# A change to a kernel

A Trainium2 kernel in raw Bass for eight cores. Each change is traced through the code before it is run; then its result is given, and at the end why.

## The inputs

From the reference program:

~~~python
kernel_name = 'mk_recurrent_d2_jaxref_r8_0ba7a1'
~~~

The reference program's inputs, by name, type and shape, before any split over the cores:

~~~text
L0_attn_x: float32 [4, 256, 512]
L0_attn_wq: float32 [512, 512]
L0_attn_wk: float32 [512, 512]
L0_attn_wv: float32 [512, 512]
L0_attn_wo: float32 [512, 512]
L0_ffn_gate_w: float32 [8, 512]
L0_ffn_gate_b: float32 [8]
L0_ffn_expert_w: float32 [8, 512, 512]
L0_ffn_expert_b: float32 [8, 512]
L1_attn_w_qkv: float32 [768, 512]
L1_attn_b_qkv: float32 [768]
L1_attn_w_dense: float32 [512, 512]
L1_attn_b_dense: float32 [512]
L1_ffn_router_w: float32 [4, 512]
L1_ffn_A: float32 [4, 16, 512]
L1_ffn_B: float32 [4, 512, 16]
~~~

## The kernel

This version passes the check below. Parts that the changes do not touch are left out, as marked.

~~~python
from collections import namedtuple
from contextlib import ExitStack
import numpy as np
import concourse.bass as bass
from concourse import mybir
from concourse.alu_op_type import AluOpType as ALU
F32 = mybir.dt.float32
F16 = mybir.dt.float16
BF16 = mybir.dt.bfloat16
U32 = mybir.dt.uint32
ACT = mybir.ActivationFunctionType
AX = mybir.AxisListType
CORES = 8
BATCH, SEQ, C = 4, 256, 512
P = 128
TILES = SEQ // P
CH = C // P
QT = (TILES, 1)
HEADS, HD = 32, 16
KV_HEADS = 8
GROUP = 4
PAIRS = GROUP // 2
GROUPS = HEADS // GROUP
# ... lines 24 to 29 left out
RANK, LORA = 16, 4
# ... lines 31 to 39 left out
LATE = W_QKV0 // 512
# ... lines 41 to 44 left out
SLOTS = 6
# ... lines 46 to 50 left out
def build(nc, a):
    ctx = ExitStack()
    with ctx:
        def sb(name, shape, dt=F32):
            return ctx.enter_context(nc.sbuf_tensor(name, shape, dt))
        def ps(name, shape, dt=F32):
# ... lines 57 to 64 left out
        bias = sb("bias", [P, 2, 512], F16)
# ... lines 66 to 101 left out
        qT1 = w_all[:, LATE + 1].rearrange("p a c (j n) -> p (a c) j n", j=PAIRS)[:, :, :, 0:P]
        qmT = sb("qmT", [P, PAIRS, SEQ], F16)
        p32 = sb("p32", [P, 4 * 512])
        rot, cosx = p32, p32[:, W_QKV1:2 * W_QKV1]
# ... lines 106 to 118 left out
        chosen = sb("chosen", [P, TILES, EXPERTS], F16)
        below = sb("below", [P, TILES, EXPERTS], F16)
# ... lines 121 to 123 left out
        first = sb("first", [P, 1], mybir.dt.int32)
# ... lines 125 to 127 left out
        chosenT = sb("chosenT", [EXPERTS, SEQ], F16)
# ... lines 129 to 134 left out
        mid = sb("mid", [P, LORA * RANK])
        mid16 = sb("mid16", [P, 2, LORA * RANK], F16)
        midT = sb("midT", [P, P], F16)
# ... lines 138 to 142 left out
        tT = psT[:, :].bitcast(F16)
        o_ps = psO[:, 0:TILES * GROUP * (HD + 1)].rearrange("p (t h v) -> p t h v", t=TILES, h=GROUP)
        both = """x_in xn bn mv var rstd xt_ps xt_hi xt_lo proj small rope v_hi v_lo qk_hi qk_lo cleared logits top top_at top_f
            attn at_ps at_hi at_lo out th gated weighed"""
        one = """const x_32 x_out w_hi w_lo ones made masks rot cosx swap flags
            mid_raw chosen chosen_T chosenT permT ranks place slot_of early first perm upper nat_hi nat_lo gather xs_hi xs_lo twice apart mine ffn_in expert mixed y_hi y_lo y_ps resid
            t1 q_t k_t s_ps s_max t2 qm_t st p32 p_hi p_lo p_lo_rest pv recip ident k_low
            r_bias r_exp r_first r_sel r_eg r_sum r_rec r_gate mid mid_hi mid_lo mid_ps midT delta v_ps final
            queries1 keys1 q_in k_in k_first k_rest p32_first off_diag q_again0 k_again0 qk_again1"""
        names = one.split() + [n + l for n in both.split() for l in "01"] + [f"staged{i}" for i in range(SLOTS + EXTRA)]
        s = {n: ctx.enter_context(nc.semaphore("s_" + n)) for n in names}
        block = ctx.enter_context(nc.Block())
        pieces, until = [], {}
        def block_of(e):
            return (e + LATE) % EXPERTS
        def weight(name, dst, src, at, width):
# ... lines 159 to 161 left out
            until[name] = len(pieces)
        def small_weight(name, dst, src):
            pieces.append((dst, src))
            until[name] = len(pieces)
        for part in range(3):
            weight(f"qkv0_{part}", w_all[:, part], a["w_qkv0"][part], 0, 512)
            if part == 0:
                small_weight("small", w_small[:], a["w_small"])
        for e in range(EXPERTS):
            weight(f"exp{e}", w_all[:, block_of(e)], a["w_exp"][e], 0, 512)
        weight("o0", w_o0, a["w_o0"], 0, C)
        small_weight("bias", bias[:], a["bias"])
        weight("kv1", w_qkv1, a["w_kv1"], 512, 256)
        weight("q1", w_qkv1, a["w_q1"], 0, 512)
        small_weight("b", w_b[:], a["w_b"])
        weight("o1", w_o1, a["w_o1"], 0, C)
        N = len(pieces)
# ... lines 179 to 183 left out
        def slot_at(n):
            if n < SLOTS:
                return slots[:, n, :]
            half, n = (late[0], n - SLOTS) if n < SLOTS + 2 else (late[1], n - SLOTS - 2)
            return half[:, SLOT * n:SLOT * (n + 1)]
# ... lines 189 to 200 left out
        E0 = until["exp0"] - 1
        HI_FIRST, HI_LAST = [E0 + k for k in (0, 1, 4, 6, 9, 11, 14, 16)], [E0 + k for k in (0, 3, 5, 8, 10, 13, 15, 17)]
        LO_FIRST, LO_LAST = [E0 - 1] + [E0 + k for k in (1, 3, 5, 8, 10, 13, 15)], HI_FIRST
        class Pieces:
            count = WHOLE
            def until(self, up_to):
                lo, self.count = self.count, max(self.count, up_to)
                return range(lo, self.count)
        def heads(x, lo, hi):
            return x[:, lo:hi].rearrange("p (h d) -> p h d", d=HD)
        def stacks(l, t, part):
            if part == 1:
                return ks0[:, t] if l == 0 else ks1[:, t]
            return qs[0][:, t] if l == 0 else qs[1][:, 0, part // 2 * HEADS // 2:(part // 2 + 1) * HEADS // 2]
        def stacked(l, part, lo, hi):
            src = heads(rot, lo, hi)
# ... lines 217 to 223 stand in the diff
            return t + 1 if l == 0 else TILES - t
        def maxima_before(n):
            return 3 * min(n, GROUPS) + 2 * max(n - GROUPS, 0)
        def score_banks(l):
            return 3 if l == 0 else 2
        start_pe = [("turn", 0, 0), ("keep_warm", 2), ("queries0", 0, 0), ("turn", 0, 1), ("queries0", 0, 1), ("queries0", 1, 0), ("small", 0), ("queries0", 1, 1),
                    ("proj", 0, 0, 1), ("proj", 0, 1, 1), ("proj", 0, 0, 2)]
        start_act = [("turn", 0, 0), ("turn", 0, 1), ("weights", 4), ("natural",), ("proj", 0, 0, 0), ("weights", 5), ("stack", 0, 0, 0), ("proj", 0, 1, 0), ("weights", 7),
                     ("stack", 0, 1, 0), ("proj", 0, 0, 1), ("stack", 0, 0, 1), ("proj", 0, 1, 1), ("again", 0, 1), ("stack", 0, 1, 1), ("again", 1, 1), ("proj", 0, 0, 2), ("weights", 8)]
# ... lines 233 to 248 stand in the diff
        def on_pe(x):
            return x[0] not in OFF_PE
        def out0_bank(t):
            return (2, 1)[t]
        def y_bank(t):
            return (4, 3)[t]
        OUT0_FIRST = (STEPS // 2, STEPS // 2)
        START_BANK = {("queries0", 0, 0): 2, ("queries0", 0, 1): 2, ("queries0", 1, 0): 4, ("queries0", 1, 1): 4, ("turn", 0, 0): 0, ("turn", 0, 1): 1, ("proj", 0, 0, 0): 2, ("proj", 0, 1, 0): 4, ("small", 0): 3, ("proj", 0, 0, 1): 5, ("proj", 0, 1, 1): 6,
                      ("proj", 0, 0, 2): 1, ("keep_warm", 2): 6}
        BETWEEN_BANK = {("turn", 1, 1): 5, ("keep_warm", 4): 0, ("proj", 1, 1, 0): 6, ("turn", 1, 0): 0, ("proj", 1, 1, 1): 1, ("proj", 1, 0, 1): 2, ("queries", 0): 5,
                        ("proj", 1, 1, 2): 6, ("keys", 0): 0, ("small", 1): 5, ("out0", 0): 2, ("out0", 1): 1, ("out0_rest", 0): 2, ("out0_rest", 1): 1,
                        ("y", 0): 4, ("y", 1): 3, ("gate", 0): 4, ("gate", 1): 3}
        def program(job, start, run0, between, run1):
            for x in start:
                job(START_BANK.get(x, 0), *x)
            run0(turns(0))
            for x in between:
                job(BETWEEN_BANK.get(x, 0), *x)
# ... lines 267 to 272 left out
        K_AT = PAIRS * SEQ
        MID_AT = K_AT + 2 * P
        def turned_queries(l):
            w = P * QT[l]
            return tT[:, 0:PAIRS * w].rearrange("p (j n) -> p j n", j=PAIRS)
        def turned_chunk(l):
            return psW[:, 0:P * TILES] if l == 0 else psT[:, K_AT // 2:K_AT // 2 + P * QT[l]]
        def queries(x, pair):
            return qT[x.group % 2][:, pair, :] if x.layer == 0 else qT1[:, x.group, pair, :]
        def keys(x, pair):
# ... lines 283 to 312 left out
        def _(sp):
            for t in range(TILES):
                sp.dma_start(x0[:, t, :], a["x"][:, t, :]).then_inc(s[f"x_in{t}"], 16)
            for i in range(N):
# ... lines 317 to 328 left out
        def _(pool):
# ... lines 330 to 344 left out
            def clear(l):
# ... lines 346 to 355 left out
            clear(0)
# ... lines 357 to 360 left out
                               pattern=[[1, P]], channel_multiplier=-1).then_inc(s["upper"], 1)
            def rms(l, t):
                pool.wait_ge(s[f"var{l}"], done(l, t))
                pool.tensor_tensor(rstd[:, t:t + 1], var_eps[:, t:t + 1], minus_half[:, t:t + 1], ALU.pow).then_inc(s[f"rstd{l}"], 1)
            def job(_, kind, *at):
                if kind == "var":
# ... lines 367 to 372 stand in the diff
                        m = number0(t, part)
                        lo, hi = 512 * m, 512 * (m + 1)
                    else:
                        m, lo, hi = PROJ1[t, part]
                    pool.wait_ge(s[f"qk_hi{l}"], m + 1)
                    dst, src, low = stacks(l, t, part), stacked(l, part, lo, hi), (2 if part == 1 else 1) * HD
                    pool.tensor_tensor(dst[..., low:low + HD], src, dst[..., 0:HD], ALU.subtract).then_inc(s[f"qk_lo{l}"], 1)
# ... lines 380 to 402 left out
            program(job, start_pool, run0, between_pool, run1)
        @block.scalar
        def _(act):
            so_far = Pieces()
            def split(up_to):
                for i in so_far.until(up_to):
                    act.wait_ge(*staged(i))
                    if i == until[f"exp{EXPERTS - 1}"]:
                        act.wait_ge(s["w_lo"], halves(SLOTS + EXTRA))
                    if i == until[f"exp{EXPERTS - LATE - 1}"]:
                        act.wait_ge(s["v_ps"], TILES)
                    dst, src = piece(i)
                    act.activation(dst[:, 0], src, ACT.Copy, scale=WS).then_inc(s["w_hi"], 1)
            def job(bank, kind, *at):
                ps = bank_of[bank]
                half = ps.bitcast(F16)
                if kind in ("weights", "high"):
                    split(*at)
                elif kind == "turn":
                    l, t = at
                    act.wait_ge(s[f"xt_ps{l}"], done(l, t))
# ... lines 424 to 428 left out
                elif kind == "proj":
                    l, t, part = at
                    if l == 0 and part < 2:
# ... lines 432 to 435 left out
                        dst2 = rot[:, 512 * m:512 * (m + 1)].rearrange("p (n two) -> p n two", two=2)
                        act.activation(dst2[:, :, 0], src2[:, :, 1], ACT.Copy, scale=rope0[:, t, 1:2])
                        act.activation(dst2[:, :, 1], src2[:, :, 0], ACT.Copy, scale=rope0[:, t, 2:3]).then_inc(s["rot"], 1)
# ... lines 439 to 441 left out
                    elif part == 1:
                        act.wait_ge(s["cosx"], PROJ1[t, part][0] + 1)
                        act.activation(vs[1][:, t, :, 0:HD], heads(ps, 128, 256), ACT.Copy, scale=OUT).then_inc(s["v_hi1"], 1)
                elif kind == "stack":
                    l, t, part = at
                    if l == 0:
                        m = number0(t, part)
                        lo, hi = 512 * m, 512 * (m + 1)
                    else:
                        m, lo, hi = PROJ1[t, part]
                    dst = stacks(l, t, part)
                    act.wait_ge(s[f"rope{l}"], m + 1)
                    act.activation(dst[..., 0:HD], stacked(l, part, lo, hi), ACT.Copy).then_inc(s[f"qk_hi{l}"], 1)
                    if l == 1:
                        j = 1 if part == 1 else 2
                        act.activation(dst[..., j * HD:(j + 1) * HD], stacked(l, part, lo, hi), ACT.Copy).then_inc(s["qk_again1"], 1)
# ... lines 458 to 474 left out
                    act.activation(y_split[:, 0, t, :], ffn[:, t, :], ACT.Copy, scale=OUT).then_inc(s["y_hi"], 1)
                elif kind == "choose" and at[0] == 1:
                    act.wait_ge(s["r_bias"], 1)
                    act.activation(r_exp[:], logits[1][:, 0, 0:LORA], ACT.Exp, bias=r_bias[:, 0:1]).then_inc(s["r_exp"], 1)
                elif kind == "gate":
# ... lines 480 to 488 stand in the diff
                    act.wait_ge(s["keys1"], at[0] + 1)
                    act.wait_ge(s["off_diag"], 1)
                    src = half.rearrange("p (h n) -> p h n", n=SEQ)[BLK:P]
                    if at[0] == 0:
                        act.activation(kT1[BLK:P, 0:2, 1, :], src[:, 0:2], ACT.Copy).then_inc(s["k_first"], 1)
                        act.activation(kT1[BLK:P, 2:4, 1, :], src[:, 2:4], ACT.Copy).then_inc(s["k_in"], 1)
                    else:
                        act.activation(kT1[BLK:P, first:first + KV_HEADS // 2, 1, :], src, ACT.Copy).then_inc(s["k_rest"], 1)
                elif kind == "mid":
                    act.wait_ge(s["mid_ps"], 1)
                    act.activation(midT[:], half[:, MID_AT:MID_AT + P], ACT.Copy).then_inc(s["midT"], 1)
                elif kind == "delta":
                    act.wait_ge(s["delta"], 1)
# ... lines 502 to 508 left out
            def turned_keys_of(x):
                if x.n > 1:
                    act.wait_ge(s["st"], x.n - 1)
                dst, src = kT[x.group % 2], tT[:, K_AT:K_AT + PAIRS * SEQ].rearrange("p (j n) -> p j n", j=PAIRS)
# ... lines 513 to 536 left out
            def chunk_hi(x):
                l, c = x.layer, x.group // 2
                act.wait_ge(s[f"at_ps{l}"], c + 1)
                act.activation(aT[l][:, 0, c, :], turned_chunk(l), ACT.Copy, scale=XS).then_inc(s[f"at_hi{l}"], 1)
            def run0(these):
                turned(these[0])
                job(4, "proj", 0, 1, 2)
                turned(these[1])
                for k in range(GROUPS):
# ... lines 546 to 548 left out
                    split(HI_FIRST[k])
# ... lines 550 to 557 left out
                    if k:
                        split(HI_LAST[k])
                split(until["bias"])
                job(0, "split_y", 0)
                split(until["q1"] - 1)
                job(0, "split_y", 1)
# ... lines 564 to 571 stand in the diff
                    if k < GROUPS:
                        with_maxima(these[k])
                    if k:
# ... lines 575 to 581 stand in the diff
            act.activation(r_bias[:], minus_half[:, 0:1], ACT.Exp)
            program(job, start_act, run0, between_act, run1)
        @block.vector
        def _(dve):
            def wait_alone(name, value):
                dve.wait_ge(s["const"], 16)
                dve.wait_ge(s[name], value)
            so_far = Pieces()
            def split(up_to):
                for i in so_far.until(up_to):
                    dst, src = piece(i)
                    dve.wait_ge(s["w_hi"], halves(i + 1))
                    dve.scalar_tensor_tensor(out=dst[:, 1], in0=src, scalar=WS, in1=dst[:, 0],
                                             op0=ALU.mult, op1=ALU.subtract).then_inc(s["w_lo"], 1)
            def norm_stats(l, t):
                dve.bn_stats(stats[:, t, :], x0[:, t, :]).then_inc(s[f"bn{l}"], 1)
            def norm_var(l, lo, hi, count):
                dve.wait_ge(s[f"bn{l}"], count)
                for t in range(lo, hi):
                    dve.bn_aggr(mv[:, t, :], stats[:, t, :]).then_inc(s[f"mv{l}"], 1)
                dve.wait_ge(s[f"mv{l}"], count)
                dve.tensor_scalar(var_eps[:, lo:hi], mv[:, lo:hi, 1], EPS, None, ALU.add).then_inc(s[f"var{l}"], 1)
            def norm_x(l, t):
                dve.wait_ge(s[f"rstd{l}"], done(l, t))
# ... lines 606 to 616 left out
            def gate_logits(ps):
                dve.wait_ge(s["small0"], 1)
                for t in range(TILES):
                    dve.scalar_tensor_tensor(out=logits[0][:, t, :], in0=ps[:, EXPERTS * t:EXPERTS * (t + 1)], scalar=OUT,
                                             in1=gate_bias, op0=ALU.mult, op1=ALU.add).then_inc(s["logits0"], 1)
            def choose():
# ... lines 623 to 628 left out
            def slots_of(ps):
# ... lines 630 to 634 left out
                dve.tensor_reduce(slot_of[:], place[:], AX.X, ALU.add).then_inc(s["slot_of"], 1)
                dve.wait_ge(s["early"], 1)
                with nc.allow_low_precision(reason="a whole number up to 8"):
                    dve.tensor_reduce(first[:], early[:], AX.X, ALU.add).then_inc(s["first"], 1)
# ... lines 639 to 642 left out
            def shares(ps):
# ... lines 644 to 647 left out
                dve.tensor_reduce(mine[:, EXPERTS:UNITS], twice[:], AX.X, ALU.add)
                dve.wait_ge(s["apart"], 1)
                dve.tensor_tensor(mine[:, 0:EXPERTS], ps[:, 0:EXPERTS], apart[:], ALU.add).then_inc(s["mine"], 1)
            def router_logits(ps):
                dve.wait_ge(s["small1"], 1)
                dve.tensor_scalar(logits[1][:, 0, 0:LORA], ps[:, 0:LORA], OUT, None, ALU.mult).then_inc(s["logits1"], 1)
                dve.tensor_copy(mid[:], ps[:, LORA:LORA + LORA * RANK]).then_inc(s["mid_raw"], 1)
            def route():
# ... lines 656 to 660 left out
                dve.scalar_tensor_tensor(out=r_sel[:], in0=iota8[:, 0:LORA], scalar=top_f[1][:, 0, 1:2], in1=r_sel[:],
                                         op0=ALU.is_equal, op1=ALU.add).then_inc(s["r_sel"], 1)
            def gates():
# ... lines 664 to 667 left out
                dve.tensor_reduce(r_sum[:], r_exp[:], AX.X, ALU.add).then_inc(s["r_sum"], 1)
# ... lines 669 to 675 left out
                each = mid[:].rearrange("p (e r) -> p e r", e=LORA)
                dve.tensor_tensor(each, each, r_gate[:].unsqueeze(2).broadcast_to([P, LORA, RANK]), ALU.mult).then_inc(s["mid"], 1)
                dve.wait_ge(s["mid"], 1)
                dve.tensor_copy(mid16[:, 0, :], mid[:]).then_inc(s["mid_hi"], 1)
                dve.wait_ge(s["mid_hi"], 1)
                dve.tensor_tensor(mid16[:, 1, :], mid[:], mid16[:, 0, :], ALU.subtract).then_inc(s["mid_lo"], 1)
# ... lines 682 to 691 left out
            def late_values(l, t, ps, lo, hi):
                dve.wait_ge(s[f"v_hi{l}"], done(l, t))
                dve.scalar_tensor_tensor(out=vs[l][:, t, :, HD + 1:VW], in0=heads(ps, lo, hi), scalar=OUT,
                                         in1=vs[l][:, t, :, 0:HD], op0=ALU.mult, op1=ALU.subtract).then_inc(s[f"v_lo{l}"], 1)
            def job(bank, kind, *at):
                ps = bank_of[bank]
                if kind == "weights":
                    split(*at)
                elif kind == "flags":
                    flags()
                elif kind == "var":
                    t, = at
                    norm_var(1, t, t + 1, done(1, t))
                elif kind == "norm1":
                    norm_x(1, *at)
                elif kind == "turn":
                    l, t = at
                    tok = slice(t * P, (t + 1) * P)
                    dve.wait_ge(s[f"xt_hi{l}"], done(l, t))
                    dve.scalar_tensor_tensor(out=xT[:, 1, :, tok], in0=ps.rearrange("p (c n) -> p c n", c=CH), scalar=XS,
                                             in1=xT[:, 0, :, tok], op0=ALU.mult, op1=ALU.subtract).then_inc(s[f"xt_lo{l}"], 1)
# ... lines 713 to 718 left out
                elif kind == "chosen":
                    shares(ps[:, SEL_AT:SEL_AT + TILES * EXPERTS])
                    half = ps.bitcast(F16)
                    dve.wait_ge(s["chosen_T"], 1)
                    dve.tensor_scalar(permT[:], half[:, 0:TILES * SEQ].rearrange("p (t n) -> p t n", t=TILES), XS * WS, None, ALU.mult).then_inc(s["permT"], 1)
                    dve.tensor_scalar(chosenT[:], half[0:EXPERTS, TILES * SEQ:(TILES + 1) * SEQ], XS, None, ALU.mult).then_inc(s["chosenT"], 1)
# ... lines 725 to 729 left out
                elif kind == "small":
                    (gate_logits, router_logits)[at[0]](ps)
                elif kind == "choose":
                    (choose, route)[at[0]]()
# ... lines 734 to 744 left out
                elif kind == "gates":
                    gates()
                elif kind == "proj":
                    l, t, part = at
                    if l == 0 and part < 2:
                        m = number0(t, part)
                        dst = rot[:, 512 * m:512 * (m + 1)]
                        dve.wait_ge(s["rot"], number0(t, part) + 1)
                        dve.scalar_tensor_tensor(out=dst, in0=ps, scalar=rope0[:, t, 0:1], in1=dst,
                                                 op0=ALU.mult, op1=ALU.add).then_inc(s["rope0"], 1)
                    if l == 1:
                        n_h, half = KV_HEADS if part == 1 else HEADS // 2, HD // 2
                        w = HD * n_h
                        m, at_lo, at_hi = PROJ1[t, part]
                        dst = heads(rot, at_lo, at_hi)
                        dve.wait_ge(s["proj1"], m + 1)
                        for lo in (0, half):
                            hi = half - lo
                            last_ = dve.tensor_tensor(dst[:, :, lo:lo + half], heads(ps, 0, w)[:, :, hi:hi + half],
                                                      sin1[:, t, lo:lo + half].unsqueeze(1).broadcast_to([P, n_h, half]), ALU.mult)
# ... lines 765 to 774 stand in the diff
                    t, = at
                    late_values(1, t, bank_of[BETWEEN_BANK["proj", 1, t, 1]], 128, 256)
                elif kind == "expert":
                    u, = at
                    dve.wait_ge(s["expert"], u + 1)
                    if u:
# ... lines 781 to 785 left out
                    dve.scalar_tensor_tensor(out=dst, in0=ps, scalar=mine[:, u:u + 1], in1=dst,
                                             op0=ALU.mult, op1=ALU.add).then_inc(s["mixed"], 1)
                elif kind == "gate":
                    t, = at
                    dve.wait_ge(s["th0"], done(1, t))
                    dve.scalar_tensor_tensor(out=ffn[:, t, :], in0=th[:, t, :], scalar=1.0, in1=ps,
                                             op0=ALU.add, op1=ALU.mult).then_inc(s["gated0"], 1)
                elif kind == "weigh":
                    t, = at
                    ps = bank_of[out0_bank(t)]
                    dve.wait_ge(s["gated0"], done(1, t))
                    dve.wait_ge(s["out0"], done(1, t))
                    dve.scalar_tensor_tensor(out=ffn[:, t, :], in0=ps, scalar=0.5 * OUT * OUT, in1=ffn[:, t, :],
                                             op0=ALU.mult, op1=ALU.mult).then_inc(s["weighed0"], 1)
                elif kind == "resid":
                    t, = at
                    dve.wait_ge(s["weighed0"], done(1, t))
# ... lines 803 to 812 stand in the diff
                    dve.wait_ge(s["keys1"], at[0] + 1)
                    dve.wait_ge(s["off_diag"], 1)
                    if at[0] == 0:
                        dve.tensor_copy(kT1[0:BLK, 0:2, 0, :], half[0:BLK, 0:2]).then_inc(s["k_first"], 1)
                        dve.tensor_copy(kT1[0:BLK, 2:4, 0, :], half[0:BLK, 2:4]).then_inc(s["k_in"], 1)
                    else:
                        dve.tensor_copy(kT1[0:BLK, first:first + KV_HEADS // 2, 0, :], half[0:BLK]).then_inc(s["k_rest"], 1)
                elif kind == "delta":
                    dve.wait_ge(s["th1"], 1)
                    dve.scalar_tensor_tensor(out=th[:, 1, :], in0=th[:, 1, :], scalar=1.0, in1=ps,
                                             op0=ALU.add, op1=ALU.mult).then_inc(s["gated1"], 1)
# ... lines 824 to 828 left out
                elif kind == "add":
                    dve.wait_ge(s["weighed1"], 1)
                    dve.tensor_tensor(result, result, x0[:, 1, :], ALU.add).then_inc(s["final"], 1)
            def k_turned(x):
# ... lines 833 to 835 left out
                dst, src = kT[x.group % 2], tT[:, K_AT:K_AT + PAIRS * SEQ].rearrange("p (j n) -> p j n", j=PAIRS)
                dve.tensor_copy(dst[0:BLK, :, 0, :], src[0:BLK]).then_inc(s["k_t"], 1)
            def maxima(x, lo=0, hi=3):
                at, first, q = maxima_before(x.n), GROUP * x.group, qs[x.layer]
                for j in range(lo, min(hi, score_banks(x.layer))):
                    dve.wait_ge(s["s_ps"], at + j + 1)
                    if x.layer == 0 and j == 0:
                        out, src = q[:, 0, first:first + GROUP, MAXROW], psS[:, at % 2, :].rearrange("p (h k) -> p h k", h=GROUP)
                    else:
                        pair = j - (x.layer == 0)
                        out = q[:, QT[x.layer] - 1, first + PAIRS * pair:first + PAIRS * (pair + 1), MAXROW]
                        src = psS[:, (at + j) % 2, :].rearrange("p (h k) -> p h k", h=PAIRS)
# ... lines 848 to 862 left out
            def low_rest(x):
                lo, hi = low_share(x), 512 * score_banks(x.layer)
                dve.wait_ge(s["p32"], x.n + 1)
                dve.wait_ge(s["pv"], last_low(x))
                dve.tensor_tensor(low_place(x)[:, lo:hi], exact_place(x)[:, lo:hi], high_place(x)[:, lo:hi],
                                  ALU.subtract).then_inc(s["p_lo_rest"], 1)
            def chunk_lo(x):
                l, c = x.layer, x.group // 2
                dve.wait_ge(s[f"at_hi{l}"], c + 1)
                dve.scalar_tensor_tensor(out=aT[l][:, 1, c, :], in0=turned_chunk(l), scalar=XS, in1=aT[l][:, 0, c, :],
                                         op0=ALU.mult, op1=ALU.subtract).then_inc(s[f"at_lo{l}"], 1)
# ... lines 874 to 876 left out
            def run0(these):
# ... lines 878 to 882 left out
                job(4, "proj", 0, 1, 2)
                job(0, "natural")
                for k in range(GROUPS):
# ... lines 886 to 889 left out
                    split(LO_FIRST[k])
# ... lines 891 to 898 left out
                    if k == 1:
                        job(6, "chosen")
                        dve.wait_ge(s["first"], 1)
                        loaded.append(dve.value_load(first[0:1, 0:1], min_val=1, max_val=EXPERTS))
                    split(LO_LAST[k])
                    if k:
                        job(0, "expert", k - 1)
# ... lines 906 to 921 stand in the diff
                    if k + 1 < GROUPS:
                        maxima(these[k + 1])
                    else:
                        low_rest(these[GROUPS - 2])
                    if k > 2 and chunked(these[k - 3]):
# ... lines 927 to 929 left out
                    for x in beside_dve.get(k, []):
# ... lines 931 to 935 left out
                job(1, "delta")
# ... lines 937 to 955 left out
            program(job, start_dve, run0, between_dve, run1)
        @block.tensor
        def _(pe):
            def keep_warm(out, n):
# ... lines 960 to 962 left out
            keep_warm(psO[:], 12)
            pe.wait_ge(s["made"], 1)
            pe.wait_ge(s["masks"], 5)
            def product(out, lhs, t, w, lo, start=True, part=(0, STEPS)):
                at = slice(t * P, (t + 1) * P)
                steps = [(c, i, j) for c in range(CH) for i, j in ((0, 0), (0, 1), (1, 0))]
                for c, i, j in steps[slice(*part)]:
                    last_ = pe.matmul(out, lhs[:, i, c, at], w[:, j, c, lo:lo + out.shape[1]], start=start and (c, i, j) == steps[0],
# ... lines 971 to 987 left out
            def add_row(out, row, at=0):
                for j in range(2):
                    pe.matmul(out, ones[row:row + 1, :], bias[row:row + 1, j, at:at + out.shape[1]], start=j == 0, stop=False)
            def turn_q(x):
                q, g, w = qs[x.layer], x.group, QT[x.layer]
                for j in range(PAIRS):
# ... lines 994 to 998 left out
            def turn_qk(x):
# ... lines 1000 to 1009 left out
                for t in range(TILES):
                    for j in range(PAIRS):
# ... lines 1012 to 1014 left out
            def scores(x, lo=0, hi=3):
# ... lines 1016 to 1020 left out
                elif k == 0:
                    pe.wait_ge(s["q_in"], 1)
# ... lines 1023 to 1025 left out
                elif k == GROUPS // 2:
                    pe.wait_ge(s["q_in"], 2)
# ... lines 1028 to 1048 left out
            def scores_t(x):
# ... lines 1050 to 1056 left out
                if l == 0:
                    for j in range(PAIRS):
# ... lines 1059 to 1061 left out
                        for h in range(2):
                            pe.matmul(out[:, h, :], keys(x, j)[:, h, 0:P], qmT[:, j, :], start=False, stop=True, skip_group_check=True)
                else:
                    for j in range(PAIRS):
                        for h in range(2):
                            pe.matmul(place[:, 0, P * (2 * j + h):P * (2 * j + h + 1)], keys(x, j)[:, h, 0:P], qmT[:, j, 0:P],
# ... lines 1068 to 1072 left out
                for j in range(PAIRS):
                    for h in range(2):
                        last = pe.matmul(bank[:, P * (2 * j + h):P * (2 * j + h + 1)], keys(x, j)[:, h, P:SEQ],
# ... lines 1076 to 1103 left out
            def turn_chunk(x):
# ... lines 1105 to 1108 left out
                elif g > 1:
                    pe.wait_ge(s[f"at_lo{l}"], g // 2)
# ... lines 1111 to 1114 left out
            def taken(kind, *at):
                if kind == "turn":
                    return s[f"xt_lo{at[0]}"], done(*at)
                if kind == "small":
                    return (s["logits0"], TILES) if at[0] == 0 else (s["mid_raw"], 1)
                if kind == "proj":
                    l, t, part = at
                    if l == 1:
                        return (s["v_lo1"], done(1, t)) if part == 1 else (s["rope1"], PROJ1[t, part][0] + 1)
# ... lines 1124 to 1126 left out
                if kind in ("queries", "keys"):
                    return (s["q_in"], at[0] + 1) if kind == "queries" else (s[("k_in", "k_rest")[at[0]]], 2)
                if kind == "out0_rest":
                    return s["weighed0"], done(1, at[0])
                if kind == "y":
                    return s["gated0"], done(1, at[0])
# ... lines 1133 to 1138 left out
                return s[{"chosen": "chosenT", "mid": "midT", "delta": "gated1", "out1": "weighed1"}[kind]], 1
# ... lines 1140 to 1143 left out
            def job(bank, kind, *at, lo=0, hi=STEPS):
# ... lines 1145 to 1147 left out
                half = ps.bitcast(F16)
                if lo == 0 and kind != "out0_rest" and not (kind == "queries0" and at[1] == 1):
                    free(bank)
                if hi == STEPS and kind not in ("out0", "keep_warm") and not (kind == "queries0" and at[1] == 0):
# ... lines 1152 to 1155 left out
                if kind == "turn":
                    l, t = at
                    pe.wait_ge(s[f"xn{l}"], done(l, t))
                    for c in range(CH):
                        last_ = pe.transpose(ps[:, c * P:(c + 1) * P], xn[:, t, c * P:(c + 1) * P], ident32)
                    last_.then_inc(s[f"xt_ps{l}"], 1)
# ... lines 1162 to 1168 stand in the diff
                    last_.then_inc(s[f"small{l}"], 1)
                elif kind == "proj":
                    l, t, part = at
                    if l == 0:
                        if part:
                            for at_lo, at_hi, late_ in ((0, STEPS // 2, 1), (STEPS // 2, STEPS, 0)):
                                if lo < at_hi and at_lo < hi:
                                    pe.wait_ge(s["w_lo"], halves(until[f"qkv0_{part}"] - late_))
                                    if part == 1:
                                        pe.wait_ge(s["xt_lo0"], t + 1)
                                    last_ = product(ps, xT, t, w_all[:, part], 0, part=(max(lo, at_lo), min(hi, at_hi)))
                        else:
                            last_ = whole_product(ps, t)
                        if hi == STEPS:
                            last_.then_inc(s["v_ps"] if part == 2 else s["proj0"], 1)
                    else:
                        w, row, b_at, w_at = (256, B_KV, 0, 512) if part == 1 else (256, B_Q, 128 * part, 128 * part)
                        pe.wait_ge(s["w_lo"], halves(until["kv1" if part == 1 else "q1"]))
                        pe.wait_ge(s["xt_lo1"], done(1, t))
# ... lines 1188 to 1216 left out
                elif kind == "chosen":
# ... lines 1218 to 1221 left out
                    for n in range(TILES):
                        for t in range(TILES):
                            at = SEQ * n + t * P
                            pe.transpose(half[:, at:at + P], perm[:, t, n * P:(n + 1) * P], ident16[:])
                    for t in range(TILES):
                        at = SEQ * TILES + t * P
                        last_ = pe.transpose(half[0:EXPERTS, at:at + P], chosen[:, t, :], ident16[:])
                    last_.then_inc(s["chosen_T"], 1)
                elif kind == "expert":
                    u, = at
                    pe.wait_ge(s["w_lo"], halves(until[f"exp{min(u, EXPERTS - 1)}"]))
# ... lines 1233 to 1236 left out
                elif kind == "y":
                    t, = at
                    pe.wait_ge(s["w_lo"], halves(until["bias"]))
# ... lines 1240 to 1244 left out
                    for j in range(2):
                        pe.matmul(ps, chosenT[:, at], bias[0:EXPERTS, j, :], start=j == 0, stop=False)
# ... lines 1247 to 1250 left out
                elif kind == "out0":
                    t, = at
                    pe.wait_ge(s["w_lo"], halves(until["o0"]))
# ... lines 1254 to 1256 left out
                elif kind == "out0_rest":
                    t, = at
                    pe.wait_ge(s["at_lo0"], CH)
                    product(ps, aT[0], t, w_o0, 0, part=(OUT0_FIRST[t], STEPS)).then_inc(s["out0"], 1)
                elif kind == "keep_warm":
                    keep_warm(ps, *at)
                elif kind == "queries":
                    hf, = at
                    pe.wait_ge(s["qk_lo1"], PROJ1[1, 2 * hf][0] + 1)
                    pe.wait_ge(s["qk_again1"], PROJ1[1, 2 * hf][0] + 1)
# ... lines 1267 to 1270 left out
                    last_.then_inc(s["queries1"], 1)
                elif kind == "keys":
                    hf, = at
                    pe.wait_ge(s["qk_lo1"], PROJ1[0, 1][0] + 1)
                    pe.wait_ge(s["qk_again1"], PROJ1[0, 1][0] + 1)
# ... lines 1276 to 1280 left out
                elif kind == "mid":
                    pe.wait_ge(s["mid_lo"], 1)
                    pe.transpose(half[:, MID_AT:MID_AT + P], mid16[:].rearrange("p a n -> p (a n)"), ident16[:]).then_inc(s["mid_ps"], 1)
                elif kind == "delta":
                    pe.wait_ge(s["w_lo"], halves(until["b"]))
# ... lines 1286 to 1289 left out
                    last_.then_inc(s["delta"], 1)
                elif kind == "out1":
                    pe.wait_ge(s["w_lo"], halves(until["o1"]))
                    pe.wait_ge(s["at_lo1"], hi // 3)
# ... lines 1294 to 1297 left out
            def run0(these):
# ... lines 1299 to 1306 left out
                for k in range(GROUPS):
# ... lines 1308 to 1323 left out
                    if k == 1:
                        job(6, "chosen")
                        pe.wait_ge(s["first"], 1)
# ... lines 1327 to 1376 left out
def kernel(**inputs):
# ... lines 1378 to 1387 left out
    bias = np.zeros((P, 512), np.float32)
    bias[B_EXP:B_EXP + EXPERTS] = v["L0_ffn_expert_b"]
    bias[B_O] = v["L1_attn_b_dense"]
    bias[B_Q] = v["L1_attn_b_qkv"][order][:512]
# ... lines 1392 to 1407 left out
    for core in range(CORES):
        b, half = divmod(core, TILES)
# ... lines 1410 to 1426 left out
~~~

## The check

Each version is built for the chip and then run in the instruction-level simulator with its race detector on. The run must end, and the outputs must be finite and agree with the reference within bounds. A version can fail by a data race, a semaphore race, a deadlock, NaN or inf, wrong values, a read of memory that it has not written, or a refusal by the build. The simulator fills memory that was never written with NaN and refuses most reads of bytes that still belong to an earlier tile.

## Change 1, to the kernel above

~~~diff
--- before.py
+++ after.py
@@ -217,7 +217,7 @@
             return src.unsqueeze(2).broadcast_to([P, KV_HEADS, 2, HD]) if l == 1 and part == 1 else src
         def turns(l):
             return [Turn(l, g, GROUPS * l + g) for g in range(GROUPS)]
-        PROJ1 = {(1, 1): (0, 512, 640), (1, 0): (1, 0, 256), (1, 2): (2, 256, 512), (0, 1): (3, 640, 768)}
+        PROJ1 = {(1, 1): (0, 512, 640), (1, 0): (1, 0, 256), (0, 1): (2, 640, 768), (1, 2): (3, 256, 512)}
         def number0(t, part):
             return TILES * part + t
         def done(l, t):
@@ -233,16 +233,18 @@
         start_dve = [("turn", 0, 0), ("flags",), ("turn", 0, 1), ("weights", 4), ("proj", 0, 0, 0), ("weights", 5), ("again", 0, 0), ("proj", 0, 1, 0),
                      ("weights", 6), ("proj", 0, 0, 1), ("weights", 7), ("again", 1, 0), ("small", 0), ("proj", 0, 1, 1), ("choose", 0), ("proj", 0, 0, 2)]
         start_pool = [("stack", 0, 0, 0), ("stack", 0, 1, 0), ("stack", 0, 0, 1), ("stack", 0, 1, 1)]
-        between_pe = [("out0_rest", 1), ("y", 0), ("out0", 0), ("out0_rest", 0), ("turn", 1, 1), ("keep_warm", 4), ("proj", 1, 1, 1), ("proj", 1, 1, 0), ("turn", 1, 0),
-                      ("proj", 1, 1, 2), ("proj", 1, 0, 1), ("queries", 0), ("keys", 0), ("small", 1)]
-        between_act = [("gate", 1), ("gate", 0), ("high", N), ("turn", 1, 1), ("stack", 1, 1, 1), ("stack", 1, 1, 0), ("turn", 1, 0), ("proj", 1, 1, 1),
-                       ("stack", 1, 1, 2), ("stack", 1, 0, 1), ("proj", 1, 0, 1), ("queries", 0), ("keys", 0)]
-        between_dve = [("gate", 1), ("weigh", 1), ("resid", 1), ("var", 1), ("gate", 0), ("norm1", 1), ("weights", until["q1"] - 1), ("turn", 1, 1), ("weights", until["q1"]), ("weigh", 0), ("resid", 0), ("var", 0),
-                       ("proj", 1, 1, 1), ("norm1", 0), ("proj", 1, 1, 0), ("turn", 1, 0), ("proj", 1, 1, 2), ("late_values", 1), ("proj", 1, 0, 1), ("weights", until["b"]), ("late_values", 0), ("keys", 0), ("small", 1)]
-        between_pool = [("clear", 1), ("var", 1), ("var", 0), ("stack", 1, 1, 1), ("stack", 1, 1, 0), ("stack", 1, 1, 2), ("stack", 1, 0, 1)]
+        between_pe = [("out0_rest", 1), ("y", 0), ("out0", 0), ("out0_rest", 0), ("turn", 1, 1), ("keep_warm", 4), ("proj", 1, 1, 1), ("small", 1), ("turn", 1, 0),
+                      ("proj", 1, 1, 0), ("proj", 1, 0, 1), ("queries", 0), ("proj", 1, 1, 2), ("keys", 0)]
+        between_act = [("gate", 1), ("high", until["b"]), ("gate", 0), ("turn", 1, 1), ("high", N), ("stack", 1, 1, 1), ("proj", 1, 1, 1), ("turn", 1, 0),
+                       ("stack", 1, 1, 0), ("stack", 1, 0, 1), ("queries", 0), ("proj", 1, 0, 1), ("keys", 0), ("choose", 1), ("stack", 1, 1, 2)]
+        between_dve = [("gate", 1), ("weigh", 1), ("resid", 1), ("var", 1), ("gate", 0), ("norm1", 1), ("weigh", 0), ("turn", 1, 1), ("resid", 0), ("var", 0), ("weights", until["q1"]), ("norm1", 0),
+                       ("proj", 1, 1, 1), ("small", 1), ("turn", 1, 0), ("proj", 1, 1, 0), ("late_values", 1), ("proj", 1, 0, 1), ("choose", 1), ("late_values", 0), ("proj", 1, 1, 2),
+                       ("keys", 0), ("weights", until["b"])]
+        between_pool = [("clear", 1), ("var", 1), ("var", 0), ("rope", 1, 1, 1), ("stack", 1, 1, 1), ("rope", 1, 1, 0), ("stack", 1, 1, 0),
+                        ("rope", 1, 0, 1), ("stack", 1, 0, 1), ("rope", 1, 1, 2), ("stack", 1, 1, 2)]
         beside_pe = {0: [(6, "keys", 1), (0, "queries", 1)], 5: [(7, "mid")]}
-        beside_act = {0: [(6, "keys", 1)], 3: [(0, "choose", 1)], 5: [(7, "mid")], 8: [(1, "delta")]}
-        beside_dve = {0: [(6, "keys", 1), (0, "queries", 1)], 1: [(0, "weights", N - 1)], 2: [(0, "choose", 1)], 4: [(0, "gates")], 5: [(0, "weights", N)]}
+        beside_act = {0: [(0, "queries", 1)], 5: [(7, "mid")], 8: [(1, "delta")]}
+        beside_dve = {0: [(0, "gates")], 1: [(6, "keys", 1)], 2: [(0, "weights", N - 1)], 5: [(0, "weights", N)]}
         end = [(2, "out1"), (2, "add")]
         bank_of = [psW, psS[:, 0, :], psS[:, 1, :], psB[:, 0, :], psB[:, 1, :], psB[:, 2, :], psO[:], psT[:]]
         OFF_PE = ("again", "gates", "add", "weights", "choose", "split_y", "late_values")
@@ -367,6 +369,11 @@
                     rms(1, *at)
                 elif kind == "clear":
                     clear(*at)
+                elif kind == "rope":
+                    m, lo, hi = PROJ1[at[1:]]
+                    pool.wait_ge(s["swap"], m + 1)
+                    pool.wait_ge(s["cosx"], m + 1)
+                    pool.tensor_tensor(rot[:, lo:hi], cosx[:, lo:hi], rot[:, lo:hi], ALU.add).then_inc(s["rope1"], 1)
                 elif kind == "stack":
                     l, t, part = at
                     if l == 0:
@@ -480,9 +487,10 @@
                         t, = at
                         act.wait_ge(s["y_ps"], done(1, t))
                         act.activation(th[:, t, :], ps, ACT.Tanh, scale=0.5 * OUT).then_inc(s["th0"], 1)
-                elif kind == "queries" and at[0] == 0:
-                    act.wait_ge(s["queries1"], 1)
-                    act.activation(qT1[:, 0:GROUPS // 2, :, :], half.rearrange("p (g j n) -> p g j n", j=PAIRS, n=P),
+                elif kind == "queries":
+                    first = at[0] * GROUPS // 2
+                    act.wait_ge(s["queries1"], at[0] + 1)
+                    act.activation(qT1[:, first:first + GROUPS // 2, :, :], half.rearrange("p (g j n) -> p g j n", j=PAIRS, n=P),
                                    ACT.Copy).then_inc(s["q_in"], 1)
                 elif kind == "keys":
                     first = at[0] * KV_HEADS // 2
@@ -564,8 +572,7 @@
                 chunk_hi(these[GROUPS - 1])
                 split(until["q1"])
             def run1(these):
-                for x in beside_act[0]:
-                    job(*x)
+                job(6, "keys", 1)
                 for k in range(GROUPS + 1):
                     if k:
                         softmax(these[k - 1], 0)
@@ -575,7 +582,7 @@
                         softmax(these[k - 1], 1)
                     if k > 2 and chunked(these[k - 3]):
                         chunk_hi(these[k - 3])
-                    for x in beside_act.get(k, []) if k else []:
+                    for x in beside_act.get(k, []):
                         job(*x)
                 chunk_hi(these[GROUPS - 1])
             act.wait_ge(s["masks"], 1)
@@ -765,10 +772,6 @@
                         last_.then_inc(s["swap"], 1)
                         dve.tensor_tensor(heads(cosx, at_lo, at_hi), heads(ps, 0, w),
                                           cos1[:, t, :].unsqueeze(1).broadcast_to([P, n_h, HD]), ALU.mult).then_inc(s["cosx"], 1)
-                        dve.wait_ge(s["swap"], m + 1)
-                        dve.wait_ge(s["cosx"], m + 1)
-                        dve.tensor_tensor(rot[:, at_lo:at_hi], cosx[:, at_lo:at_hi], rot[:, at_lo:at_hi],
-                                          ALU.add).then_inc(s["rope1"], 1)
                     if l == 0 and part == 2:
                         late_values(0, t, ps, 0, 512)
                 elif kind == "late_values":
@@ -803,10 +806,6 @@
                     dve.tensor_tensor(x0[:, t, :], x0[:, t, :], ffn[:, t, :], ALU.add).then_inc(s["resid"], 1)
                     dve.wait_ge(s["resid"], done(1, t))
                     norm_stats(1, t)
-                elif kind == "queries" and at[0] == 1:
-                    dve.wait_ge(s["queries1"], 2)
-                    dve.tensor_copy(qT1[:, GROUPS // 2:GROUPS, :, :],
-                                    ps.bitcast(F16).rearrange("p (g j n) -> p g j n", j=PAIRS, n=P)).then_inc(s["q_in"], 1)
                 elif kind == "keys":
                     half = ps.bitcast(F16).rearrange("p (h n) -> p h n", n=SEQ)
                     first = at[0] * KV_HEADS // 2
@@ -906,16 +905,16 @@
                         if k + 1 == GROUPS:
                             low_rest(these[k])
                         outputs(these[k - 1])
-                split(until["o0"] - 1)
+                split(until["o0"])
                 job(0, "expert", GROUPS - 1)
-                split(until["o0"])
+                split(until["bias"])
                 job(0, "split_y", 0)
                 job(7, "expert", EXPERTS)
                 outputs(these[GROUPS - 1])
-                split(until["bias"])
                 job(0, "split_y", 1)
+                split(until["kv1"])
                 chunk_lo(these[GROUPS - 1])
-                split(until["kv1"])
+                split(until["q1"] - 1)
             def run1(these):
                 maxima(these[0])
                 for k in range(GROUPS):
@@ -1162,7 +1161,7 @@
                 elif kind == "small":
                     l, = at
                     pe.wait_ge(s["w_lo"], halves(until["small"]))
-                    pe.wait_ge(s[f"xt_lo{l}"], TILES)
+                    pe.wait_ge(s[f"xt_lo{l}"], (TILES, done(1, TILES - 1))[l])
                     for i in range(QT[l]):
                         width = EXPERTS if l == 0 else W_SMALL - ROUTER_AT
                         last_ = product(ps[:, width * i:width * (i + 1)], xT, i + TILES - QT[l], w_small, (0, ROUTER_AT)[l])
~~~

### Trace

1. Hunks in order.
- PROJ1: (0,1) takes number 2 with columns 640–768; (1,2) takes number 3 with 256–512.
- Lists: `small 1` and `proj 1 1 2` move, `choose 1` enters the between lists, `high` is cut at `until["b"]`, and Pool gains four `rope` jobs. Beside lists: ACT takes `queries 1`, DVE does `gates` at 0 and `keys 1` at 1.
- Pool job `rope`: reads cosx and rot, writes rot, increments rope1.
- ACT `queries` serves both halves: qT1, queries1, q_in.
- ACT run1: `keys 1` first, then beside_act also at k = 0.
- DVE loses the rope add and its `queries 1`.
- DVE run0 tail: splits of o0, bias, kv1 and q1-1 move earlier.
- PE `small`: the wait on xt_lo1 falls from 2 to 1.

2. Numbers of the projections. PE order in between_pe is (1,1), (1,0), (0,1), (1,2): m = 0, 1, 2, 3. DVE's `proj` order is the same, Pool's ropes and stacks follow it, and ACT's stacks are 111, 110, 101, 112. Each waits for m+1 on proj1, swap, cosx, rope1 or qk_hi1. `queries 0` waits qk_lo1 ≥ 2, `keys` ≥ 3, `queries 1` ≥ 4, all from `PROJ1[...][0] + 1`. Keys need parts m = 0 and m = 2, and 3 covers both. The counts agree.

3. Is Pool's add legal and ordered? Operands are p32 slices: F32, in SBUF, from partition 0; no PSUM. DVE writes rot in two half-head instructions, and only the second increments swap. The Trainium skill's PSUM page calls the VectorE queue strict FIFO, so swap at m+1 follows both writes. Pool waits `s["swap"], m + 1` and `s["cosx"], m + 1`. The output equals in1 element by element. Pool's later stack reads rot after qk_hi1 ≥ m+1, which ACT raises only after rope1 ≥ m+1, so Pool's own write has completed. Columns of different m are disjoint, so DVE's next projection does not touch what Pool reads.

4. Freeing projection banks. Bank 6 holds `proj 1 1 0`, then `proj 1 1 2`. `taken` gives rope1 ≥ 2 for the first; Pool's rope 110 follows cosx 2, which follows DVE's PSUM reads. `keys 1` in bank 6 meets rope1 ≥ 4 the same way. Banks 1 and 2 are freed by v_lo1; late_values follow the swap and cosx reads on DVE and follow ACT's v_hi1. Ordered.

5. Bank 5 now runs turn 11, small 1, queries 0. small 1 frees on xt_lo1 ≥ 1; queries 0 frees on mid_raw ≥ 1, incremented by router_logits' last read. Bank 0 runs keep_warm, turn 10, keys 0 (xt_lo1 ≥ 2), queries 1 (k_in ≥ 2). No reader is left behind.

6. Does `small 1` with xt_lo1 ≥ 1 read unwritten xT? QT[1] = 1, so i = 0 and the tile is `i + TILES - QT[l]` = 1. `turn 1 1` is first and done(1,1) = 1, so the first xt_lo1 is tile 1. The value is exact: `done(1, TILES - 1)` = 1.

7. Cycle search, between.
- DVE: turn 11 needs PE turn 11, which needs xn1 = 1 from norm1 1, earlier on DVE. weigh 0 needs out0 = 2, and PE's out0_rest 0 stands before turn 11.
- PE proj 110 needs w_lo through q1, and DVE does it before norm1 0. ACT split q1 at the end of run0, so w_hi is there.
- PE queries 0 needs qk_again1 ≥ 2: ACT stack 110, after turn 10 only.
- ACT stack 101 stands before queries 0 and needs rope1 = 3, hence DVE proj 101, hence PE proj 101, which is before PE queries 0.
- DVE late_values 0 needs ACT proj 101, behind ACT queries 0, behind PE queries 0; none of these needs later DVE work.
- ACT choose 1 needs r_bias from DVE's choose 1, which precedes late_values 0 and keys 0.
- ACT stack 112 last needs rope1 = 4, from DVE proj 112, before DVE keys 0.

There is no cycle in the printed order.

8. run0 tail. ACT's HI_LAST[7] is E0+17. With two pieces per expert that is through o0, so DVE's `split(until["o0"])` before expert 7 has its w_hi. ACT then does bias before its split_y 0, and q1-1 before its split_y 1; DVE wants bias before split_y 0, kv1 after split_y 1, and q1-1 after chunk_lo. Each w_hi comes from ACT work that does not need the waiting DVE instruction. Could kv1's low half overwrite expert weights in use? DVE has already passed `job(7, "expert", EXPERTS)` with expert ≥ 9, so those products have ended. The layout of w_qkv1 against other tiles is left out.

9. `high` until b, before gate 0. Only the b piece is new there, since q1 was split in run0. Destination `w_b[:]` is addressed as a whole tile, like `w_small[:]`; its declaration is left out. The o1 pieces come after gate 0 and turn 11, later than before. DVE's low halves for b and o1 also come later, while delta and out1 wait on w_lo.

10. Can softmax of layer 1 overwrite p32 while Pool still reads rot for stack 112? ACT writes p32 first at k = 1, `softmax(these[0], 1)`. At the end of k = 0 ACT runs queries 1, waiting `queries1` ≥ 2; PE issued that after qk_lo1 ≥ 4, raised by Pool's stack 112. The chain orders Pool's last rot read before the write.

11. `queries 1` on ACT: first = 4, output qT1[:, 4:8], source 1024 F16 elements of bank 0 viewed as 4 × 2 × 128. q_in goes 1, then 2, both from ACT, so no mixed incrementers. Scores at k = 4 wait q_in ≥ 2.

12. `gates` at k = 0 needs r_exp, raised by ACT choose 1 before run1. mid was written by small 1. PE's mid waits mid_lo, and the beside index 5 stands on PE and ACT. `choose` on DVE follows small 1 by program order with logits1 raised; the inner waits are mostly left out.

13. `keys 1` on DVE is now one turn later. Bank 6 is psO, also the home of o_ps. Could PE start outputs of group 0 in psO before DVE has copied kT1's half? `taken` holds (k_rest, 2) for bank 6, so any `free(6)` covers both copies. Whether layer 1's output goes through it is in left-out lines of PE's run1, as is the place of scores(2) before that wait. On the printed side, DVE at k = 1 does maxima(2) and then the copy, needing no output of group 0. Open, with nothing printed against it.

14. First scores overwrite banks 1 and 2. DVE's keys 0 comes after both late_values and after proj 112, so k_first and k_in from DVE follow the last reads there; queries 0 in bank 5 is copied before q_in ≥ 1.

15. Weighing: numbering, bank frees, the narrowed wait and the cross-engine rope all close. The riskiest new access is Pool's read and write of rot beside DVE and ACT, closed by `pool.wait_ge(s["swap"], m + 1)` and the rope1 waits. The rest of the risk is psO in step 13 (a race or a deadlock) and unseen aliasing. The forecast is a pass.

Verdict before the run: it passes the check (chance of passing: 77 in 100).

### Result

The version passed the check.

## Why change 1 passed

A near version deadlocked:

~~~text
DeadlockException: Deadlock detected!
simulate(): machine quiescent with 54 timeline(s) still parked — deadlock:
  core 0 I-117: parked on SemWait { wait: SyncWait { sync_type: semaphore, id: 170, ant_name: Some("s_final"), wait_mode: sem_ge_imm, wait_value: Some(1), wait_reg: None }, receive_overhead_ns: 0 }
  core 0 I-203: parked on SemWait { wait: SyncWait { sync_type: semaphore, id: 110, ant_name: Some("s_swap"), wait_mode: sem_ge_imm, wait_value: Some(2), wait_reg: None }, receive_overhead_ns: 8 }
[cut]
~~~

From that version to this one:

~~~diff
--- before.py
+++ after.py
@@ -1162,5 +1162,5 @@
                     l, = at
                     pe.wait_ge(s["w_lo"], halves(until["small"]))
-                    pe.wait_ge(s[f"xt_lo{l}"], TILES)
+                    pe.wait_ge(s[f"xt_lo{l}"], (TILES, done(1, TILES - 1))[l])
                     for i in range(QT[l]):
                         width = EXPERTS if l == 0 else W_SMALL - ROUTER_AT
~~~

Easiest place to break: `("small", 1)` now stands before `("turn", 1, 0)` in `between_pe`, on one queue. It waits for `s["xt_lo1"]`. The second count of that semaphore comes from DVE's `turn 1 0`, which waits for `xt_hi1` at `done(1, 0)` = 2; ACT's `turn 1 0` waits for `xt_ps1` = 2, and that comes from PE's own `turn 1 0`, behind `small 1`. A wait for 2 would therefore hold PE on its own later instruction. The new value, `(TILES, done(1, TILES - 1))[l]`, is 1 for layer 1, met by `turn 1 1`. It is also enough: `QT[1]` is 1, so the product reads only tile `i + TILES - QT[l]` = 1.

The near version kept `TILES`. Its message shows I-203 parked on `s_swap` ≥ 2. The only printed wait of that form is Pool's `rope` for (1, 0), m = 1. `swap` reaches 2 in DVE's `proj 1 1 0`, listed after DVE's `small 1`, which waits for PE's `small1`. I-117 on `s_final` ≥ 1 waits for the end of the program. The PE wait is not in the lines shown, but it is the only line that differs between the two versions: with 2 the run deadlocks, and with 1 for layer 1 it ends. The rule, that an in-order queue cannot wait for what it issues later, follows from the code.

The trace in hindsight. The forecast was right. Step 6 decided it: it found that one count suffices for tile 1. It tested only for an unwritten read, though; step 7's cycle search left out PE's `small 1`, so the self-wait that the old value causes was never stated. No step that the forecast rests on is false. Step 9 is loose on one point: DVE's split to `N - 1` moves from index 1 to index 2, but `(0, "weights", N)` stays at index 5, so the last piece of o1 does not move later in the list. Step 8's piece counts, step 9's `w_b`, step 10's first write of p32 by ACT, and step 12's inner waits rest on left-out lines. Step 3's strict FIFO order is weaker than the completion it is used for. The result settles step 13's open question about `psO` in the simulator; on a chip it is not run.

To carry over. When a job is moved ahead of another on the same in-order queue, recount each semaphore value it waits for and follow each count to its source; a count produced through the job it overtook must drop out, and the smaller count must still cover the bytes read.
